# A change to a kernel

A Trainium2 kernel in raw Bass for eight cores. Each change is traced through the code before it is run; then its result is given, and at the end why.

## The inputs

From the reference program:

~~~python
kernel_name = 'mk_seq_preln_d1_jaxref_1024_73b811'
def setup_inputs(seed: int = 0):
    np.random.seed(seed)
    _w = jnp.asarray
    def _L0_attn_setup():
        import jax, jax.numpy as jnp
        import numpy as np
        B, S, D = (2, 2048, 1024)
        H, DH = (16, 64)
        WINDOW = 128
        key = jax.random.key(seed)
        k1, k2, k3 = jax.random.split(key, 3)
        x = jax.random.normal(k1, (B, S, D), dtype=jnp.float32)
        w_qkv = jax.random.normal(k2, (D, 3 * D), dtype=jnp.float32) * (1.0 / np.sqrt(D))
        w_out = jax.random.normal(k3, (D, D), dtype=jnp.float32) * (1.0 / np.sqrt(D))
        return {'x': x, 'w_qkv': w_qkv, 'w_out': w_out}
    _L0_attn_in = _L0_attn_setup()
    def _L0_ffn_setup():
        import jax, jax.numpy as jnp
        import numpy as np
        QB = 127.0
        EPS = 1e-05
        def _ste(x, q):
            return x + jax.lax.stop_gradient(q - x)
        def bitlinear(x, W, b):
            w_scale = jnp.clip(jnp.mean(jnp.abs(W)), EPS, None)
            Wq = _ste(W, jnp.clip(jnp.round(W / w_scale), -1.0, 1.0) * w_scale)
            x_scale = jnp.clip(jnp.max(jnp.abs(x), axis=-1, keepdims=True), EPS, None)
            xq = _ste(x, jnp.clip(jnp.round(x * (QB / x_scale)), -QB - 1.0, QB) * (x_scale / QB))
            return jnp.einsum('bnd,hd->bnh', xq, Wq) + b
        key = jax.random.key(seed)
        k0, k1, k2 = jax.random.split(key, 3)
        B, N, D = (8, 4096, 1024)
        H = int(D * 4.0)
        x = jax.random.normal(k0, (B, N, D), dtype=jnp.float32)
        W1 = jax.random.normal(k1, (H, D), dtype=jnp.float32) * 0.02
        b1 = jnp.zeros((H,), dtype=jnp.float32)
        W2 = jax.random.normal(k2, (D, H), dtype=jnp.float32) * 0.02
        b2 = jnp.zeros((D,), dtype=jnp.float32)
        return {'x': x, 'W1': W1, 'b1': b1, 'W2': W2, 'b2': b2}
    _L0_ffn_in = _L0_ffn_setup()
    _d = {
        "L0_attn_x": _L0_attn_in["x"],
        "L0_attn_w_qkv": _L0_attn_in["w_qkv"],
        "L0_attn_w_out": _L0_attn_in["w_out"],
        "L0_ffn_W1": _L0_ffn_in["W1"],
        "L0_ffn_b1": _L0_ffn_in["b1"],
        "L0_ffn_W2": _L0_ffn_in["W2"],
        "L0_ffn_b2": _L0_ffn_in["b2"],
    }
    _x0 = _d["L0_attn_x"]
    _d["L0_attn_x"] = jax.random.normal(jax.random.fold_in(jax.random.key(seed), 1), (16, 2048, 1024), dtype=_x0.dtype)
    del _x0
    return _d
~~~

## The kernel

This version passes the check below. Parts that the changes do not touch are left out, as marked.

~~~python
import numpy as np
import ml_dtypes
from contextlib import ExitStack
import concourse.bass as bass
import concourse.mybir as mybir
from concourse.bass_utils import run_bass_kernel_spmd
F32 = mybir.dt.float32
BF16 = mybir.dt.bfloat16
F16 = mybir.dt.float16
F8 = mybir.dt.float8e4
AF = mybir.ActivationFunctionType
ALU = mybir.AluOpType
AX = mybir.AxisListType
B, S, D = 16, 2048, 1024
NCORES = 8
SEQ_PC = B // NCORES
T = 128
TPS = S // T
DC = D // 128
HN, DH = 16, 64
HF = 4096
NEG = -1.0e9
RND = 1536.0
RNW = 192.0
BIG = 3.0e38
_SB_BASE = 16640
_SB_TOP = 229376
# ... lines 28 to 33 left out
def _build(nt):
    ntok = nt * T
    nstep = 4 * nt
    nc = bass.Bass("TRN2", target_bir_lowering=False)
    x_d = nc.dram_tensor("xc", [ntok, D], F32, kind="ExternalInput").ap()
    wqkv_d = nc.dram_tensor("wqkv", [D, 3 * D], F32, kind="ExternalInput").ap()
    wout_d = nc.dram_tensor("wout", [D, D], F32, kind="ExternalInput").ap()
    w1_d = nc.dram_tensor("w1t", [D, HF], F32, kind="ExternalInput").ap()
    w2_d = nc.dram_tensor("w2t", [HF, D], F32, kind="ExternalInput").ap()
    b1_d = nc.dram_tensor("b1", [HF], F32, kind="ExternalInput").ap()
    b2_d = nc.dram_tensor("b2", [D], F32, kind="ExternalInput").ap()
    identb_d = nc.dram_tensor("identb", [128, 128], BF16, kind="ExternalInput").ap()
    masks_d = nc.dram_tensor("masks", [128, 384], F32, kind="ExternalInput").ap()
    y_d = nc.dram_tensor("y", [ntok, D], F32, kind="ExternalOutput").ap()
    x1_d = nc.dram_tensor("x1sp", [ntok, D], F32, kind="Internal").ap()
# ... lines 49 to 56 left out
    identb = sb("identb", 128, BF16)
    masks = sb("masks", 384, F32)
# ... lines 59 to 68 left out
    fhc = [sb("fhc0", 8, F32), sb("fhc1", 8, F32)]
# ... lines 70 to 76 left out
    wqkv = sb("wqkv_sb", DC * 3 * D, BF16)
# ... lines 78 to 82 left out
    xlnT = [sb("xlnT%d" % i, D, BF16) for i in range(2)]
# ... lines 84 to 88 left out
    PT = [sb("PT%d" % i, D, BF16) for i in range(2)]
    attn = sb("attn", D, BF16)
    attnT = sb("attnT", D, BF16)
    stg = [sb("stg%d" % i, D, F32) for i in range(2)]
# ... lines 93 to 103 left out
    hb = [sb("hb%d" % i, 512, F32) for i in range(4)]
    assert cur[0] <= A1, cur[0]
    cur[0] = A1
    hq = sb("hq", HF, F16)
    hqT = sb("hqT", HF, BF16)
    assert cur[0] <= A2
    x1r = [xr[2], xr[3], xr[4], xr[0]]
    xcb = stg[0:2]
    xq = xln.bitcast(F16)
    xqT = xlnT[0]
    yb = msc
    b1q = sb("b1q", D, F32, at=tern_at)
    xqb = xln
    hqb = hq.bitcast(BF16)
    with ExitStack() as ctx:
        def ps(name, n, dt):
            return ctx.enter_context(nc.psum_tensor(name, [128, n], dt)).ap()
        sc = [ps("sc0", 512, F32), ps("sc1", 512, F32)]
        av = ps("av", 1024, F32)
        fb = [ps("f0", 512, F32), ps("f1", 512, F32)]
        tb = [ps("tA", 1024, BF16), ps("tB", 1024, BF16)]
        tbf = [tb[0].bitcast(F32), tb[1].bitcast(F32)]
        SEMS = []
        def sem(name):
            s = _Sem(name)
            s.h = ctx.enter_context(nc.semaphore(name))
            SEMS.append(s)
            return s
        ESEM = {"pe": sem("sP"), "dve": sem("sV"), "act": sem("sA"),
                "pool": sem("sG")}
        d_const = sem("dC")
        d_bias = [sem("dB%d" % i) for i in range(5)]
        d_xlnT = [sem("dU%d" % i) for i in range(2)]
        d_at = sem("dA")
        d_wst = [sem("dW%d" % i) for i in range(16)]
        d_x = [sem("dX%d" % i) for i in range(5)]
        d_stg = [sem("dS%d" % i) for i in range(6)]
        d_sp = [sem("dP%d" % i) for i in range(5)]
        d_x1 = [sem("dL%d" % i) for i in range(4)]
        d_y = [sem("dY%d" % i) for i in range(2)]
        d_xt = sem("dT")
        d_tq = [sem("dQ%d" % i) for i in range(4)]
        QUEUE = {"pe": [], "dve": [], "act": [], "pool": [], "sp": []}
        def op(q, fn, waits=(), sig=True):
            s = ESEM[q] if sig else None
            QUEUE[q].append(([w for w in waits if w is not None], fn, s, 1))
            if s is None:
                return None
            s.n += 1
            return (s, s.n)
        def dma(q, out, in_, s, waits=()):
            QUEUE[q].append((
                [w for w in waits if w is not None],
                lambda e: e.dma_start(out=out, in_=in_), s, 16))
            s.n += 16
            return (s, s.n)
        def dma_tr(out, in_, s, waits=()):
            o = out.rearrange("p (c k) -> p c k", c=8)
            QUEUE["sp"].append((
                [w for w in waits if w is not None],
                lambda e: e.dma_start_transpose(out=o, in_=in_), s, 16))
            s.n += 16
            return (s, s.n)
        def mm(out, lhsT, rhs, start, stop, waits=(), sig=False):
            return op("pe", lambda e: e.matmul(out=out, lhsT=lhsT, rhs=rhs,
                                               start=start, stop=stop),
                      waits, sig)
        def tr(out, in_, ident, waits=(), sig=False):
            return op("pe", lambda e: e.transpose(out=out, in_=in_,
                                                  identity=ident), waits, sig)
        def act(out, in_, func, waits=(), bias=None, scale=None, accum=None):
            kw = {}
            if bias is not None:
                kw["bias"] = bias
            if scale is not None:
                kw["scale"] = scale
            if accum is not None:
                kw["accum_out"] = accum
            return op("act", lambda e: e.activation(out=out, in_=in_, func=func,
                                                    **kw), waits)
        def ts(q, out, in0, s1, s2, op0, op1=None, waits=()):
            if op1 is None:
                return op(q, lambda e: e.tensor_scalar(
# ... lines 187 to 190 left out
        def tt(q, out, in0, in1, o, waits=()):
            return op(q, lambda e: e.tensor_tensor(out=out, in0=in0, in1=in1,
                                                   op=o), waits)
        def stt(out, in0, s, in1, op0, op1, waits=(), accum=None):
            if accum is None:
                return op("dve", lambda e: e.scalar_tensor_tensor(
                    out=out, in0=in0, scalar=s, in1=in1, op0=op0, op1=op1),
                    waits)
            return op("dve", lambda e: e.scalar_tensor_tensor(
                out=out, in0=in0, scalar=s, in1=in1, op0=op0, op1=op1,
                accum_out=accum), waits)
# ... lines 202 to 205 left out
        def recip(out, in_, waits=()):
            return op("dve", lambda e: e.reciprocal(out=out, in_=in_), waits)
        def vcopy(out, in_, waits=()):
            return op("dve", lambda e: e.tensor_copy(out=out, in_=in_), waits)
        def memset(q, ap_, val, waits=()):
            return op(q, lambda e: e.memset(ap_, val), waits)
        tk = {}
        def tok(*key):
            return tk.get(key if len(key) > 1 else key[0])
        tfree = [None, None]
        tturn = [0]
        def tbank():
            i = tturn[0]
            tturn[0] = 1 - i
            return i
        k1 = memset("pool", c_eps, 1e-5)
        k1 = memset("pool", c_rnd, RND)
        tk["konst"] = k1
        def load_x(t):
            s = t % 5
            tk["x", t] = dma("sp", xr[s], x_d[t * T:(t + 1) * T, :], d_x[s],
                             [tok("spill", t - 5), tok("sq", t - 5)])
# ... lines 228 to 240 left out
        npc = len(pieces)
        piece_ld = {}
        def piece_load(i):
            src, dst, key = pieces[i]
            piece_ld[i] = dma("sp", wst[i % 16], src, d_wst[i % 16],
                              [tok("cast", i - 16)])
        def piece_cast(i):
            src, dst, key = pieces[i]
            w = [piece_ld[i]]
            if i % 2 == 0:
                v = vcopy(dst, wst[i % 16], w)
                tk[key + ("v",)] = v
            else:
                v = act(dst, wst[i % 16], AF.Copy, w)
                tk[key + ("a",)] = v
            tk["cast", i] = v
        for i in range(8):
            piece_load(i)
            if i == 3:
                load_x(1)
        def ln1_stats(t):
            x = xr[t % 5]
            c = lnc[t % 2]
            a = None
            for h in range(2):
                a = op("dve", lambda e, o=c[:, 6 * h:6 * h + 6],
                       i=x[:, h * 512:(h + 1) * 512]: e.bn_stats(out=o, in_=i),
                       [tok("x", t), tok("xln", t - 2), tok("ln", t - 2)])
            tk["mv", t] = op("dve", lambda e: e.bn_aggr(
                out=c[:, 12:14], in_=c[:, 0:12]), [a])
        def ln1_rstd(t):
            c = lnc[t % 2]
            b = act(c[:, 14:15], c[:, 13:14], AF.Ln,
                    [tok("mv", t), tok("konst")], bias=c_eps)
            tk["ln", t] = act(c[:, 15:16], c[:, 14:15], AF.Exp, [b],
                              scale=-0.5)
        def ln1_nmr(t):
            c = lnc[t % 2]
            tk["nmr", t] = op("dve", lambda e: e.scalar_tensor_tensor(
                out=c[:, 16:17], in0=c[:, 12:13], scalar=-1.0,
                in1=c[:, 15:16], op0=ALU.mult, op1=ALU.mult), [tok("ln", t)])
        def xln_(t):
            c = lnc[t % 2]
            tk["xln", t] = ts("pool", xln, xr[t % 5], c[:, 15:16], c[:, 16:17],
                              ALU.mult, ALU.add,
                              [tok("nmr", t), tok("ln", t), tok("x", t),
                               tok("xlnT", t - 1)])
        def x_pe(t):
            b = tbank()
            for c in range(DC):
                tk["X", t] = tr(tb[b][:, c * 128:(c + 1) * 128],
                                xln[:, c * 128:(c + 1) * 128], identb,
                                [tok("xln", t), tfree[b], tok("cb")]
                                if c == 0 else (), sig=(c == DC - 1))
            tk["xlnT", t] = tfree[b] = act(xlnT[t % 2], tb[b], AF.Copy,
                                           [tok("X", t)])
        def x_tr(t):
            tk["xlnT", t] = dma_tr(xlnT[t % 2], xln, d_xlnT[t % 2],
                                   [tok("xln", t), tok("V", t - 2, 1)])
        ffree = [None, None]
        def qk_pe(t, g, half):
            p = None
            w = [tok("xlnT", t), ffree[half], tok("w", g, "v"),
                 tok("w", g, "a")]
            for pr in range(4):
                col = g * D + (half * 4 + pr) * 128
                for c in range(DC):
                    p = mm(fb[half][:, pr * 128:(pr + 1) * 128],
                           wqkv[:, c * 3 * D + col:c * 3 * D + col + 128],
                           xlnT[t % 2][:, c * 128:(c + 1) * 128],
                           c == 0, c == DC - 1, w, sig=(pr == 3 and c == 7))
                    w = ()
            tk["QK"[g], t, half] = p
        def qk_ev(t, g, half):
            if g == 0:
                dst = qT[t % 2][:, half * 512:(half + 1) * 512]
            else:
                o = (t % 3) * D + half * 512
                dst = kT[:, o:o + 512]
            ffree[half] = act(dst, fb[half], AF.Copy,
                              [tok("QK"[g], t, half),
                               tok("S", 4 * (t - 2) + 3)])
            tk["qT" if g == 0 else "kT", t, half] = ffree[half]
        def v_pe(t, half):
            w = [tok("xlnT", t), ffree[half], tok("w", 2, "v"),
                 tok("w", 2, "a")]
            p = None
            for c in range(DC):
                o = c * 3 * D + 2 * D + half * 512
                p = mm(fb[half], xlnT[t % 2][:, c * 128:(c + 1) * 128],
                       wqkv[:, o:o + 512], c == 0, c == DC - 1,
                       w if c == 0 else (), sig=(c == DC - 1))
            tk["V", t, half] = p
        def v_ev(t, half):
            ffree[half] = act(vh[t % 3][:, half * 512:(half + 1) * 512],
                              fb[half], AF.Copy,
                              [tok("V", t, half), tok("AV", 4 * (t - 2) + 3)])
            tk["vh", t, half] = ffree[half]
        kT4 = kT.rearrange("p (s r k) -> p s r k", s=3, r=8)
        def keys_of(t, pr, lo):
            if t % TPS == 0:
                return kT4[lo:lo + 64, t % 3, pr, :]
            s = t % 3
            if s == 0:
                return kT4[lo:lo + 64, 0:3:2, pr, :]
            return kT4[lo:lo + 64, s - 1:s + 1, pr, :]
        def s_pe(j):
            t, c = j // 4, j % 4
            n = 128 if t % TPS == 0 else 256
            w = [tok("qT", t, c // 2), tok("kT", t, c // 2), tok("TTR", j - 1)]
            p = None
            for pp in range(2):
                pr = 2 * c + pp
                for o in range(2):
                    p = mm(sc[o][:, pp * 256:pp * 256 + n],
                           qT[t % 2][64 * o:64 * o + 64,
                                     pr * 128:(pr + 1) * 128],
                           keys_of(t, pr, 64 * o), True, True, w,
                           sig=(pp == 1 and o == 1))
                    w = ()
            tk["S", j] = p
        def ttr(j):
            t, c = j // 4, j % 4
            first = t % TPS == 0
            n = 128 if first else 256
            if first:
                m = masks[:, 128:256]
            elif t % 3 == 0:
                m = masks[:, 128:384]
            else:
                m = masks[:, 0:256]
            v = None
            w = [tok("S", j), tok("cm"), tok("EXP", j - 2), tok("EXP", 4 * (t - 2) + 3)]
            for pp in range(2):
                for o in range(2):
                    hh = pp * 2 + o
                    col = 4 * c + hh
                    v = op("dve", lambda e, i=sc[o][:, pp * 256:pp * 256 + n],
                           u=msc[j % 2][:, hh * 256:hh * 256 + n],
                           a=cells[t % 2][:, col:col + 1]:
                           e.tensor_tensor_reduce(
                               out=u, in0=i, in1=m, scale=-0.125, scalar=BIG,
                               op0=ALU.add, op1=ALU.min, accum_out=a), w)
                    tk["ttr", j, hh] = v
                    w = ()
            tk["TTR", j] = v
        def ex(j, hh):
            t, c = j // 4, j % 4
            n = 128 if t % TPS == 0 else 256
            col = 4 * c + hh
            cl = cells[t % 2]
            v = act(probs[j % 2][:, hh * 256:hh * 256 + n],
                    msc[j % 2][:, hh * 256:hh * 256 + n], AF.Exp,
                    [tok("ttr", j, hh), tok("T", j - 2), tok("rcp", t - 2, 1)],
                    bias=cl[:, col:col + 1], scale=-1.0,
                    accum=cl[:, 16 + col:17 + col])
            if hh == 3:
                tk["EXP", j] = v
# ... lines 399 to 445 left out
        def norm(t, half):
            cl = cells[t % 2]
            a = recip(cl[:, 32 + 8 * half:40 + 8 * half],
                      cl[:, 16 + 8 * half:24 + 8 * half],
                      [tok("EXP", 4 * t + 2 * half + 1)])
            tk["rcp", t, half] = a
            r = cl[:, 32 + 8 * half:40 + 8 * half]
            tk["N", t, half] = tt(
                "dve",
                attn[:, half * 512:(half + 1) * 512].rearrange(
                    "p (h d) -> p h d", h=8),
                av[:, half * 512:(half + 1) * 512].rearrange(
                    "p (h d) -> p h d", h=8),
                r.unsqueeze(2).to_broadcast([128, 8, 64]), ALU.mult,
                [a, tok("AV", 4 * t + 2 * half + 1), tok("attnT", t - 1)])
        def at_tr(t):
            tk["attnT", t] = dma_tr(attnT, attn, d_at,
                                    [tok("N", t, 0), tok("N", t, 1),
                                     tok("O", t - 1, 1)])
        def o_pe(t, half, dst, free):
            w = [tok("attnT", t), free, tok("w", 3, "v"), tok("w", 3, "a")]
            p = None
            for c in range(DC):
                o = c * D + half * 512
                p = mm(dst, attnT[:, c * 128:(c + 1) * 128], wout[:, o:o + 512],
                       c == 0, c == DC - 1, w if c == 0 else (),
                       sig=(c == DC - 1))
            tk["O", t, half] = p
# ... lines 474 to 480 left out
        def ln2_sum(t):
# ... lines 482 to 484 left out
            tk["nmean", t] = ts("dve", nmean[:, t:t + 1],
                                rsum[:, 2 * t:2 * t + 1], -1.0 / D, None,
                                ALU.mult, waits=[a])
        def ln2_sq(t):
            tk["sq", t] = act(junk, xr[t % 5], AF.Square,
                              [tok("R", t, 0), tok("R", t, 1),
                               tok("nmean", t), tok("sq", t - 1)],
                              bias=nmean[:, t:t + 1],
                              accum=ssq[:, t:t + 1])
        def spill(t):
            tk["spill", t] = dma("pool", x1_d[t * T:(t + 1) * T, :], xr[t % 5],
                                 d_sp[t % 5],
                                 [tok("R", t, 0), tok("R", t, 1)])
# ... lines 498 to 512 left out
        task_ld = {}
        def task_src(kind, i):
            if kind in ("a1", "q1"):
                return w1_d[(i // 4) * 128:(i // 4 + 1) * 128,
                            (i % 4) * D:(i % 4 + 1) * D]
            return w2_d[i * 128:(i + 1) * 128, :]
        def slot(n):
            return n % 6 if n < 96 else n % 2
        last_user = {}
        prior = {}
        for n in range(ntask):
            prior[n] = last_user.get(slot(n))
            last_user[slot(n)] = n
        def task_load(n):
            kind, i = tasks[n]
            k = slot(n)
            task_ld[n] = dma("sp", stg[k], task_src(kind, i), d_stg[k],
                             [tok("task", prior[n]), tok("w", 3, "a"),
                              tok("w", 3, "v")])
        def scale_sum(g):
            tk["wsum", g] = red(wsc[:, 10 + g:11 + g],
                                absc[:, 32 * g:32 * g + 32],
                                ALU.add, [tok("absa", g), tok("absv", g)])
        def scale_pe(g):
            b = tbank()
            p = mm(tbf[b][:, 0:1], ones, wsc[:, 10 + g:11 + g], True, True,
                   [tok("wsum", g), tfree[b], tok("ones")], sig=True)
# ... lines 540 to 544 left out
            tk["thr", g] = ts("dve", wsc[:, o + 3:o + 4], wsc[:, o:o + 1],
                              1.0 / 127.0, None, ALU.mult, waits=[a])
        def task_pool(n):
            kind, i = tasks[n]
# ... lines 549 to 553 left out
        def task_run(n):
            kind, i = tasks[n]
            s = stg[slot(n)]
            g = 0 if kind[1] == "1" else 1
            if kind[0] == "a":
                a = absc[:, 32 * g + i:32 * g + i + 1]
                if i % 2 == 0:
                    v = red(a, s, ALU.add, [task_ld[n]], absv=True)
                    tk["absv", g] = v
                else:
                    v = act(s, s, AF.Abs, [task_ld[n]], accum=a)
                    tk["absa", g] = v
                tk["task", n] = v
            else:
                if g == 0:
                    o = (i // 4) * HF + (i % 4) * D
                    dst = W1q[:, o:o + D]
                else:
                    dst = W2q[:, i * D:(i + 1) * D]
                w = tern[i % 2]
                v = ts("dve", w, w, RNW + 1.0, RNW - 1.0, ALU.min, ALU.max,
                       [tok("task", n)])
                v = op("dve", lambda e: e.tensor_scalar(
                    out=dst, in0=w, scalar1=-RNW, scalar2=None, op0=ALU.add,
                    saturate=False),
                    [v, tok("w", 3, "a"), tok("w", 3, "v")]
                    + [tok("task", k) for k in range(90, 96) if g == 1])
                tk["ternq", i % 2] = v
                tk["wq", g] = v
# ... lines 583 to 589 left out
        def load_bias(i):
# ... lines 591 to 597 left out
            tk["b1", i] = dma("sp", b1s[i],
                              b1_d[i * D:(i + 1) * D].partition_broadcast(128),
                              d_bias[i], w)
        def front_pool(t, waits=()):
            tk["xc", t] = ts("pool", xcb[t % 2], x1r[t % 4], 1.0,
                             nmean[:, t:t + 1], ALU.mult, ALU.add,
                             waits=[tok("x1", t), tok("nmean", t),
                                    tok("xq", t - 2)] + list(waits))
        def add_bias(t):
            x = x1r[t % 4]
            tk["xbias", t] = tt("pool", x, x, b2b, ALU.add,
                                [tok("b2"), tok("xc", t)])
        def front_max(t):
            c = fqc[t % 2]
            a = red(c[:, 0:1], xcb[t % 2], ALU.max,
                    [tok("xc", t), tok("hb", t - 2, 7)], absv=True)
            a = ts("dve", c[:, 1:2], c[:, 0:1], rstd2[:, t:t + 1], 1e-5,
                   ALU.mult, ALU.max, [a, tok("rstd2", t)])
            r = recip(c[:, 2:3], c[:, 1:2], [a])
            r = ts("dve", c[:, 3:4], c[:, 2:3], rstd2[:, t:t + 1], 127.0,
                   ALU.mult, ALU.mult, [r])
            tk["sq1", t] = r
            tk["dq", t] = ts("dve", c[:, 4:5], c[:, 1:2], wsc[:, 3:4], None,
                             ALU.mult, waits=[a, tok("thr", 0)])
        def front_q(t):
            c = fqc[t % 2]
            a = ts("dve", xq, xcb[t % 2], c[:, 3:4], RND,
                   ALU.mult, ALU.add,
                   [tok("sq1", t), tok("xqT", t - 1) if t else tok("xlnT", nt - 1)])
            tk["xq", t] = ts("dve", xqb, xq, -RND, None, ALU.add, waits=[a])
        def xt(t):
            tk["xqT", t] = dma_tr(xqT, xqb, d_xt,
                                  [tok("xq", t), tok("W1", t - 1, 7),
                                   tok("V", nt - 2, 1)])
        ub = [sc[0], sc[1], fb[0], fb[1]]
        ufree = [None] * 4
        def ubank(t, u):
            return (2, 3, 2, 3, 2, 3, 0, 1)[u] if t == 0 else u % 4
        def w1_pe(t, u):
            b = ubank(t, u)
            w = [tok("xqT", t), ufree[b], tok("wq", 0)]
            p = None
            for c in range(DC):
                o = c * HF + u * 512
                p = mm(ub[b], xqT[:, c * 128:(c + 1) * 128],
                       W1q[:, o:o + 512], c == 0, c == DC - 1,
                       w if c == 0 else (), sig=(c == DC - 1))
            tk["W1", t, u] = p
        def pre_gelu(t, u):
            c = fqc[t % 2]
            b = ubank(t, u)
            tk["hb", t, u] = ufree[b] = stt(
                hb[u % 4], ub[b], c[:, 4:5], b1s[u // 2][:, (u % 2) * 512:(u % 2 + 1) * 512],
                ALU.mult, ALU.add,
                [tok("W1", t, u), tok("dq", t), tok("b1", u // 2),
                 tok("V", nt - 1, 1),
                 tok("gelu", t, u - 4) if u >= 4 else tok("gelu", t - 1, u + 4)])
        def gelu(t, u):
            tk["gelu", t, u] = act(
                hbuf[:, u * 512:(u + 1) * 512], hb[u % 4], AF.Gelu,
                [tok("hb", t, u), tok("V", nt - 1, 1), tok("hmax", t - 1, u // 2),
                 tok("rnd", t - 1, u // 2)])
        def hmax(t, r):
            tk["hmax", t, r] = red(
                fhc[t % 2][:, r:r + 1], hbuf[:, r * 1024:(r + 1) * 1024],
                ALU.max, [tok("gelu", t, 2 * r + 1), tok("out", t - 2)],
                absv=True)
        def fh(t):
# ... lines 666 to 669 left out
            tk["fh", t] = ts("dve", c[:, 6:7], c[:, 5:6], 127.0, None,
                             ALU.mult, waits=[r])
            tk["s2", t] = ts("dve", c[:, 7:8], c[:, 4:5], wsc[:, 8:9], None,
                             ALU.mult, waits=[a, tok("thr", 1)])
        def rnd(t, r):
            tk["rnd", t, r] = act(
                hq[:, r * 1024:(r + 1) * 1024],
                hbuf[:, r * 1024:(r + 1) * 1024], AF.Identity,
                [tok("fh", t), tok("hqT", t - 1, r), tok("O", nt - 1, 1)],
                bias=c_rnd, scale=fhc[t % 2][:, 6:7])
        def unoff(t, r):
            tk["hq", t, r] = ts("dve", hqb[:, r * 1024:(r + 1) * 1024],
                                hq[:, r * 1024:(r + 1) * 1024], -RND, None,
                                ALU.add, waits=[tok("rnd", t, r)])
        def tq(t, r):
            tk["hqT", t, r] = dma_tr(hqT[:, r * 1024:(r + 1) * 1024],
                                     hqb[:, r * 1024:(r + 1) * 1024], d_tq[r],
                                     [tok("hq", t, r), tok("W2", t - 1)])
        def w2_pe(t, k0, k1):
            p = None
            for k in range(k0, k1):
                w = []
                if k == 0:
                    w = [tok("out", t - 1), tok("wq", 1)]
                if k % 8 == 0:
                    w = w + [tok("hqT", t, k // 8)]
                for n in range(2):
                    p = mm(av[:, n * 512:(n + 1) * 512],
                           hqT[:, k * 128:(k + 1) * 128],
                           W2q[:, k * D + n * 512:k * D + (n + 1) * 512],
                           k == 0, k == 31, w, sig=(k == 31 and n == 1))
                    w = ()
            if k1 == 32:
                tk["W2", t] = p
        def out(t):
            tk["out", t] = stt(yb[t % 2], av, fhc[t % 2][:, 7:8], x1r[t % 4],
                               ALU.mult, ALU.add,
                               [tok("W2", t), tok("s2", t), tok("xbias", t),
                                tok("y", t - 2), tok("EXP", nstep - 1)])
            tk["y", t] = dma("sp", y_d[t * T:(t + 1) * T, :], yb[t % 2],
                             d_y[t % 2], [tok("out", t)])
        ln1_stats(0)
        ln1_rstd(0)
        ln1_nmr(0)
        xln_(0)
        x_pe(0)
        for i in range(8, 12):
            piece_load(i)
        dma("sp", masks, masks_d, d_const, [tk["cb"]])
        tk["cm"] = (d_const, d_const.n)
        for i in range(8):
            piece_cast(i)
        ln1_stats(1)
        ln1_rstd(1)
        ln1_nmr(1)
        xln_(1)
        x_pe(1)
        for i in range(12, 24):
            piece_load(i)
            if i == 15:
                load_x(2)
        load_x(3)
        for i in range(8, 16):
            piece_cast(i)
        for g in range(2):
            for h in range(2):
                qk_pe(0, g, h)
                qk_ev(0, g, h)
        for i in range(24, npc):
            piece_load(i)
        for i in range(16, 24):
            piece_cast(i)
        s_pe(0)
        ttr(0)
        for h in range(2):
            v_pe(0, h)
            v_ev(0, h)
        for hh in range(4):
            ex(0, hh)
        load_x(4)
        at_step = [[] for _ in range(nstep)]
        n = 0
        for j in range(4, nstep):
            k = 1
            if j < 40 and j % 3 == 0:
                k = 2
            elif 40 <= j < 80 and j % 8 == 5:
                k = 2
            for _ in range(k):
                if n < ntask:
                    at_step[j].append(n)
                    n += 1
        assert n == ntask
        assert max(j for j in range(nstep) if at_step[j]) <= nstep - 10
        step_of = {n: j for j in range(nstep) for n in at_step[j]}
        sum_step = {step_of[31] + 1: 0, step_of[91] + 1: 1}
        to_load = list(range(ntask))
        def fill(t, c, h):
            last = t + 1 == nt
            if c == 2 and t >= 1:
                def res():
                    ffree[h] = resid(t - 1, h, fb[h])
                return (lambda: o_pe(t - 1, h, fb[h], ffree[h])), res
            if c == 2:
                return None, None
            if not last:
                if c < 2:
                    return ((lambda: qk_pe(t + 1, c, h)),
                            (lambda: qk_ev(t + 1, c, h)))
                return (lambda: v_pe(t + 1, h)), (lambda: v_ev(t + 1, h))
            u = {0: 0, 1: 2, 3: 4}[c] + h
            def mms():
                ufree[2 + h] = ffree[h]
                w1_pe(0, u)
            def ev():
# ... lines 785 to 789 left out
        for j in range(nstep):
            t, c = j // 4, j % 4
            f1, e1 = fill(t, c, 0)
            f2, e2 = fill(t, c, 1)
            nxt = j + 1 < nstep
            mine = at_step[j]
            late = t == nt - 1
            if j == 3:
                tk["ones"] = memset("pool", ones, 1.0,
                                    [tok("w", 3, "a"), tok("w", 3, "v")])
            while j >= 2 and to_load and (prior[to_load[0]] is None or
                               tok("task", prior[to_load[0]]) is not None):
                task_load(to_load.pop(0))
            for n in at_step[j + 1] if nxt else ():
                if tasks[n][0][0] == "q":
                    task_pool(n)
            if c == 1 and 2 <= t and t + 3 < nt:
                load_x(t + 3)
            if nxt:
                s_pe(j + 1)
                ttr(j + 1)
            if prev_ev is not None:
                prev_ev()
            if c == 3 and t >= 1:
                ln2_sum(t - 1)
                spill(t - 1)
            if nxt:
                ex(j + 1, 0)
                ex(j + 1, 1)
            if c == 0 and t >= 2:
                ln2_sq(t - 2)
            if c == 2 and t + 2 < nt:
                ln1_rstd(t + 2)
            if f1 is not None:
                f1()
                e1() if c != 2 and not late else None
            for n in mine:
                if tasks[n][0][0] == "a":
                    task_run(n)
            if c == 1:
                for n in mine:
                    if tasks[n][0][0] == "q":
# ... lines 832 to 835 left out
            if j >= 1:
                av_pe(j - 1)
            if c == 0 and t >= 1:
                norm(t - 1, 1)
                at_tr(t - 1)
            if c == 2 and f1 is not None:
                e1()
            if c == 2:
                norm(t, 0)
                if t + 2 < nt:
                    ln1_nmr(t + 2)
                    xln_(t + 2)
                    x_tr(t + 2)
            t_pe(j)
            pt_ev(j, on_act=((c == 2 and any(tasks[n][0][0] == "q"
                                             for n in mine))
                             or (late and c < 2)))
            if late and c != 2:
                e1()
            if f2 is not None:
                f2()
            prev_ev = e2
            if c != 1:
                for n in mine:
                    if tasks[n][0][0] == "q":
                        task_run(n)
            if c == 1 and t + 2 < nt:
                ln1_stats(t + 2)
            if j in sum_step:
                scale_sum(sum_step[j])
            if j - 1 in sum_step:
                scale_pe(sum_step[j - 1])
            if j < 2:
                for i in range(24 + 4 * j, 28 + 4 * j):
                    piece_cast(i)
            if t == nt - 3 and c == 3:
                load_x1(0)
                load_bias(0)
            if t == nt - 2:
                if c == 0:
                    ln2_rstd(0, nt - 4)
                    front_pool(0, [tok("task", n) for n in
                                   range(ntask - 2, ntask)])
                if c == 1:
# ... lines 880 to 888 left out
            if late:
                if c == 1:
                    load_x1(2)
                if c == 2:
                    for u in range(4):
                        gelu(0, u)
                if c == 3:
                    front_max(1)
                    front_q(1)
        ufree[0] = ufree[1] = tok("TTR", nstep - 1)
        lt = nt - 1
        av_pe(nstep - 1)
        for u in (4, 5):
            pre_gelu(0, u)
        norm(lt, 1)
        at_tr(lt)
        for u in (6, 7):
            w1_pe(0, u)
            pre_gelu(0, u)
        xt(1)
        hmax(0, 0)
        hmax(0, 1)
        for u in range(4, 8):
            gelu(0, u)
        hmax(0, 2)
        hmax(0, 3)
        fh(0)
        for h in range(2):
            o_pe(lt, h, av[:, h * 512:(h + 1) * 512], tok("N", lt, 1))
        for r in range(4):
            rnd(0, r)
        for u in range(4):
            w1_pe(1, u)
            pre_gelu(1, u)
# ... lines 923 to 927 left out
        for h in range(2):
            resid(lt, h, av[:, h * 512:(h + 1) * 512])
        ln2_sum(lt)
        for t in (lt - 1, lt):
            ln2_sq(t)
        spill(lt)
        tk["out", -1] = tok("R", lt, 1)
        add_bias(0)
        add_bias(1)
        front_pool(2)
        add_bias(2)
        for it in range(nt):
            if it >= 1:
                for r in range(4):
                    tq(it, r)
                out(it - 1)
            if it + 3 < nt:
                load_x1(it + 3)
            if it + 1 < nt:
                for u in range(8):
# ... lines 948 to 951 left out
                    if u % 2 == 1 and u >= 3:
                        hmax(it + 1, u // 2 - 1)
                hmax(it + 1, 3)
                fh(it + 1)
                for r in range(4):
                    rnd(it + 1, r)
                    unoff(it + 1, r)
            if it == 1:
                ln2_rstd(nt - 4, nt)
            if it == 0:
                front_max(2)
                front_q(2)
            if it + 2 < nt:
                xt(it + 2)
                if it + 3 < nt:
                    front_pool(it + 3)
                    add_bias(it + 3)
                    front_max(it + 3)
                    front_q(it + 3)
            w2_pe(it, 0, 32)
        out(nt - 1)
        QUEUE["sp"].append(([tok("y", nt - 2), tok("y", nt - 1)], None, None, 0))
        def run(q):
            def body(eng):
                seen = {}
                for waits, fn, s, amt in QUEUE[q]:
                    for ws, val in waits:
                        if val > 0 and seen.get(ws.name, 0) < val:
                            eng.wait_ge(ws.h, val)
                            seen[ws.name] = val
                    if fn is None:
                        continue
                    ins = fn(eng)
                    if s is not None:
                        ins.then_inc(s.h, amt)
# ... lines 987 to 996 left out
    identb = np.eye(128, dtype=ml_dtypes.bfloat16)
# ... lines 998 to 1001 left out
    masks = np.concatenate([m_prev, m_cur, m_prev], axis=1)
    return identb, np.ascontiguousarray(masks)
_NC_CACHE = {}
# ... lines 1005 to 1007 left out
    wqkv = np.ascontiguousarray(np.asarray(L0_attn_w_qkv, dtype=np.float32))
# ... lines 1009 to 1013 left out
    identb, masks = _consts()
    nt = SEQ_PC * TPS
    if nt not in _NC_CACHE:
# ... lines 1017 to 1031 left out
~~~

## The check

Each version is built for the chip and then run in the instruction-level simulator with its race detector on. The run must end, and the outputs must be finite and agree with the reference within bounds. A version can fail by a data race, a semaphore race, a deadlock, NaN or inf, wrong values, a read of memory that it has not written, or a refusal by the build. The simulator fills memory that was never written with NaN and refuses most reads of bytes that still belong to an earlier tile.

## Change 1, to the kernel above

~~~diff
--- before.py
+++ after.py
@@ -110,7 +110,7 @@
     x1r = [xr[2], xr[3], xr[4], xr[0]]
     xcb = stg[0:2]
     xq = xln.bitcast(F16)
-    xqT = xlnT[0]
+    xqT = xlnT
     yb = msc
     b1q = sb("b1q", D, F32, at=tern_at)
     xqb = xln
@@ -141,7 +141,7 @@
         d_sp = [sem("dP%d" % i) for i in range(5)]
         d_x1 = [sem("dL%d" % i) for i in range(4)]
         d_y = [sem("dY%d" % i) for i in range(2)]
-        d_xt = sem("dT")
+        d_xt = [sem("dT%d" % i) for i in range(2)]
         d_tq = [sem("dQ%d" % i) for i in range(4)]
         QUEUE = {"pe": [], "dve": [], "act": [], "pool": [], "sp": []}
         def op(q, fn, waits=(), sig=True):
@@ -258,6 +258,10 @@
             piece_load(i)
             if i == 3:
                 load_x(1)
+        dma("sp", masks, masks_d, d_const, [tk["cb"]])
+        tk["cm"] = (d_const, d_const.n)
+        for i in range(8, 16):
+            piece_load(i)
         def ln1_stats(t):
             x = xr[t % 5]
             c = lnc[t % 2]
@@ -293,7 +297,7 @@
                                 [tok("xln", t), tfree[b], tok("cb")]
                                 if c == 0 else (), sig=(c == DC - 1))
             tk["xlnT", t] = tfree[b] = act(xlnT[t % 2], tb[b], AF.Copy,
-                                           [tok("X", t)])
+                                           [tok("X", t), tok("V", t - 2, 1)])
         def x_tr(t):
             tk["xlnT", t] = dma_tr(xlnT[t % 2], xln, d_xlnT[t % 2],
                                    [tok("xln", t), tok("V", t - 2, 1)])
@@ -331,6 +335,16 @@
                        wqkv[:, o:o + 512], c == 0, c == DC - 1,
                        w if c == 0 else (), sig=(c == DC - 1))
             tk["V", t, half] = p
+        def v_pe_first(t):
+            w = [tok("xlnT", t), ffree[0], ffree[1]]
+            for c in range(DC):
+                for half in range(2):
+                    o = c * 3 * D + 2 * D + half * 512
+                    tk["V", t, half] = mm(
+                        fb[half], xlnT[t % 2][:, c * 128:(c + 1) * 128],
+                        wqkv[:, o:o + 512], c == 0, c == DC - 1,
+                        w + [tok("cast", 16 + c)], sig=(c == DC - 1))
+                    w = []
         def v_ev(t, half):
             ffree[half] = act(vh[t % 3][:, half * 512:(half + 1) * 512],
                               fb[half], AF.Copy,
@@ -458,6 +472,16 @@
                     "p (h d) -> p h d", h=8),
                 r.unsqueeze(2).to_broadcast([128, 8, 64]), ALU.mult,
                 [a, tok("AV", 4 * t + 2 * half + 1), tok("attnT", t - 1)])
+        def at_pe(t):
+            b = tbank()
+            for c in range(DC):
+                tk["AT", t] = tr(tb[b][:, c * 128:(c + 1) * 128],
+                                 attn[:, c * 128:(c + 1) * 128], identb,
+                                 [tok("N", t, 0), tok("N", t, 1), tfree[b]]
+                                 if c == 0 else (), sig=(c == DC - 1))
+            tk["attnT", t] = tfree[b] = act(attnT, tb[b], AF.Copy,
+                                            [tok("AT", t),
+                                             tok("O", t - 1, 1)])
         def at_tr(t):
             tk["attnT", t] = dma_tr(attnT, attn, d_at,
                                     [tok("N", t, 0), tok("N", t, 1),
@@ -526,7 +550,7 @@
         def task_load(n):
             kind, i = tasks[n]
             k = slot(n)
-            task_ld[n] = dma("sp", stg[k], task_src(kind, i), d_stg[k],
+            task_ld[n] = dma("pool", stg[k], task_src(kind, i), d_stg[k],
                              [tok("task", prior[n]), tok("w", 3, "a"),
                               tok("w", 3, "v")])
         def scale_sum(g):
@@ -626,9 +650,9 @@
                    [tok("sq1", t), tok("xqT", t - 1) if t else tok("xlnT", nt - 1)])
             tk["xq", t] = ts("dve", xqb, xq, -RND, None, ALU.add, waits=[a])
         def xt(t):
-            tk["xqT", t] = dma_tr(xqT, xqb, d_xt,
-                                  [tok("xq", t), tok("W1", t - 1, 7),
-                                   tok("V", nt - 2, 1)])
+            w = tok("W1", t - 2, 7) if t >= 2 else tok("V", nt - 2 + t, 1)
+            tk["xqT", t] = dma_tr(xqT[t % 2], xqb, d_xt[t % 2],
+                                  [tok("xq", t), w])
         ub = [sc[0], sc[1], fb[0], fb[1]]
         ufree = [None] * 4
         def ubank(t, u):
@@ -639,7 +663,7 @@
             p = None
             for c in range(DC):
                 o = c * HF + u * 512
-                p = mm(ub[b], xqT[:, c * 128:(c + 1) * 128],
+                p = mm(ub[b], xqT[t % 2][:, c * 128:(c + 1) * 128],
                        W1q[:, o:o + 512], c == 0, c == DC - 1,
                        w if c == 0 else (), sig=(c == DC - 1))
             tk["W1", t, u] = p
@@ -684,76 +708,84 @@
         def tq(t, r):
             tk["hqT", t, r] = dma_tr(hqT[:, r * 1024:(r + 1) * 1024],
                                      hqb[:, r * 1024:(r + 1) * 1024], d_tq[r],
-                                     [tok("hq", t, r), tok("W2", t - 1)])
-        def w2_pe(t, k0, k1):
-            p = None
-            for k in range(k0, k1):
+                                     [tok("hq", t, r), tok("W2", t - 1, r)])
+        def w2_pe(t, halves):
+            for k in range(32):
                 w = []
                 if k == 0:
-                    w = [tok("out", t - 1), tok("wq", 1)]
+                    w = [tok("out", t - 1, 0), tok("out", t - 1, 1),
+                         tok("wq", 1)]
                 if k % 8 == 0:
                     w = w + [tok("hqT", t, k // 8)]
-                for n in range(2):
+                for n in halves:
                     p = mm(av[:, n * 512:(n + 1) * 512],
                            hqT[:, k * 128:(k + 1) * 128],
                            W2q[:, k * D + n * 512:k * D + (n + 1) * 512],
-                           k == 0, k == 31, w, sig=(k == 31 and n == 1))
+                           k == 0, k == 31, w,
+                           sig=(k % 8 == 7 and n == halves[-1]))
                     w = ()
-            if k1 == 32:
-                tk["W2", t] = p
-        def out(t):
-            tk["out", t] = stt(yb[t % 2], av, fhc[t % 2][:, 7:8], x1r[t % 4],
-                               ALU.mult, ALU.add,
-                               [tok("W2", t), tok("s2", t), tok("xbias", t),
-                                tok("y", t - 2), tok("EXP", nstep - 1)])
-            tk["y", t] = dma("sp", y_d[t * T:(t + 1) * T, :], yb[t % 2],
-                             d_y[t % 2], [tok("out", t)])
+                if k % 8 == 7:
+                    tk["W2", t, k // 8] = p
+            for n in halves:
+                tk["W2n", t, n] = p
+        def out(t, half=None):
+            lo, hi = (0, D) if half is None else (half * 512, half * 512 + 512)
+            v = stt(yb[t % 2][:, lo:hi], av[:, lo:hi], fhc[t % 2][:, 7:8],
+                    x1r[t % 4][:, lo:hi], ALU.mult, ALU.add,
+                    [tok("W2n", t, hi // 512 - 1), tok("s2", t),
+                     tok("xbias", t), tok("y", t - 2), tok("EXP", nstep - 1)])
+            tk["out", t] = tk["out", t, 0] = tk["out", t, 1] = v
+            s = d_y[t % 2] if half != 1 else d_y[1 - t % 2]
+            tk["y", t] = dma("sp", y_d[t * T:(t + 1) * T, lo:hi],
+                             yb[t % 2][:, lo:hi], s,
+                             [v, tok("y", t - 1) if half == 1 else None])
+            tk["yh", t, half] = tk["y", t]
         ln1_stats(0)
         ln1_rstd(0)
         ln1_nmr(0)
         xln_(0)
         x_pe(0)
-        for i in range(8, 12):
-            piece_load(i)
-        dma("sp", masks, masks_d, d_const, [tk["cb"]])
-        tk["cm"] = (d_const, d_const.n)
-        for i in range(8):
+        for i in range(4):
             piece_cast(i)
         ln1_stats(1)
         ln1_rstd(1)
         ln1_nmr(1)
         xln_(1)
+        for i in range(4, 8):
+            piece_cast(i)
         x_pe(1)
-        for i in range(12, 24):
+        for i in range(16, 24):
             piece_load(i)
-            if i == 15:
-                load_x(2)
-        load_x(3)
-        for i in range(8, 16):
-            piece_cast(i)
-        for g in range(2):
-            for h in range(2):
-                qk_pe(0, g, h)
-                qk_ev(0, g, h)
+        load_x(2)
         for i in range(24, npc):
             piece_load(i)
-        for i in range(16, 24):
-            piece_cast(i)
-        s_pe(0)
-        ttr(0)
-        for h in range(2):
-            v_pe(0, h)
-            v_ev(0, h)
+        load_x(3)
+        load_x(4)
+        nxt_cast = 8
+        for t, g in ((0, 0), (1, 0), (0, 1), (1, 1)):
+            for h in range(2):
+                qk_pe(t, g, h)
+            for h in range(2):
+                for i in range(nxt_cast, nxt_cast + 2):
+                    piece_cast(i)
+                nxt_cast += 2
+                qk_ev(t, g, h)
+            if (t, g) == (0, 1):
+                s_pe(0)
+                ttr(0)
+        assert nxt_cast == 24
         for hh in range(4):
             ex(0, hh)
-        load_x(4)
+        v_pe_first(0)
+        for h in range(2):
+            v_ev(0, h)
         at_step = [[] for _ in range(nstep)]
         n = 0
-        for j in range(4, nstep):
+        for j in range(7, nstep):
             k = 1
-            if j < 40 and j % 3 == 0:
+            if j < 43 and j % 3 == 0:
                 k = 2
-            elif 40 <= j < 80 and j % 8 == 5:
+            elif 43 <= j < 80 and j % 6 == 5:
                 k = 2
             for _ in range(k):
                 if n < ntask:
@@ -766,12 +798,14 @@
         to_load = list(range(ntask))
         def fill(t, c, h):
             last = t + 1 == nt
+            if t == 0:
+                if c == 0:
+                    return (lambda: v_pe(1, h)), (lambda: v_ev(1, h))
+                return None, None
             if c == 2 and t >= 1:
                 def res():
                     ffree[h] = resid(t - 1, h, fb[h])
                 return (lambda: o_pe(t - 1, h, fb[h], ffree[h])), res
-            if c == 2:
-                return None, None
             if not last:
                 if c < 2:
                     return ((lambda: qk_pe(t + 1, c, h)),
@@ -794,15 +828,15 @@
             nxt = j + 1 < nstep
             mine = at_step[j]
             late = t == nt - 1
-            if j == 3:
+            if j == 5:
                 tk["ones"] = memset("pool", ones, 1.0,
                                     [tok("w", 3, "a"), tok("w", 3, "v")])
-            while j >= 2 and to_load and (prior[to_load[0]] is None or
-                               tok("task", prior[to_load[0]]) is not None):
-                task_load(to_load.pop(0))
             for n in at_step[j + 1] if nxt else ():
                 if tasks[n][0][0] == "q":
                     task_pool(n)
+            while j >= 5 and to_load and (prior[to_load[0]] is None or
+                               tok("task", prior[to_load[0]]) is not None):
+                task_load(to_load.pop(0))
             if c == 1 and 2 <= t and t + 3 < nt:
                 load_x(t + 3)
             if nxt:
@@ -818,11 +852,14 @@
                 ex(j + 1, 1)
             if c == 0 and t >= 2:
                 ln2_sq(t - 2)
-            if c == 2 and t + 2 < nt:
+            if c == (2 if t else 1) and t + 2 < nt:
                 ln1_rstd(t + 2)
+            if j == 2:
+                x_pe(2)
             if f1 is not None:
                 f1()
-                e1() if c != 2 and not late else None
+                if c != 2 and not late:
+                    e1()
             for n in mine:
                 if tasks[n][0][0] == "a":
                     task_run(n)
@@ -842,10 +879,13 @@
                 e1()
             if c == 2:
                 norm(t, 0)
-                if t + 2 < nt:
+                if 1 <= t and t + 2 < nt:
                     ln1_nmr(t + 2)
                     xln_(t + 2)
                     x_tr(t + 2)
+            if j == 1:
+                ln1_nmr(2)
+                xln_(2)
             t_pe(j)
             pt_ev(j, on_act=((c == 2 and any(tasks[n][0][0] == "q"
                                              for n in mine))
@@ -859,14 +899,14 @@
                 for n in mine:
                     if tasks[n][0][0] == "q":
                         task_run(n)
-            if c == 1 and t + 2 < nt:
+            if c == (1 if t else 0) and t + 2 < nt:
                 ln1_stats(t + 2)
             if j in sum_step:
                 scale_sum(sum_step[j])
             if j - 1 in sum_step:
                 scale_pe(sum_step[j - 1])
-            if j < 2:
-                for i in range(24 + 4 * j, 28 + 4 * j):
+            if 1 <= j <= 4:
+                for i in range(22 + 2 * j, 24 + 2 * j):
                     piece_cast(i)
             if t == nt - 3 and c == 3:
                 load_x1(0)
@@ -892,20 +932,21 @@
                 if c == 2:
                     for u in range(4):
                         gelu(0, u)
+                    front_pool(2)
                 if c == 3:
                     front_max(1)
                     front_q(1)
+                    xt(1)
         ufree[0] = ufree[1] = tok("TTR", nstep - 1)
         lt = nt - 1
         av_pe(nstep - 1)
         for u in (4, 5):
             pre_gelu(0, u)
         norm(lt, 1)
-        at_tr(lt)
         for u in (6, 7):
             w1_pe(0, u)
             pre_gelu(0, u)
-        xt(1)
+        at_pe(lt)
         hmax(0, 0)
         hmax(0, 1)
         for u in range(4, 8):
@@ -913,6 +954,9 @@
         hmax(0, 2)
         hmax(0, 3)
         fh(0)
+        front_max(2)
+        front_q(2)
+        xt(2)
         for h in range(2):
             o_pe(lt, h, av[:, h * 512:(h + 1) * 512], tok("N", lt, 1))
         for r in range(4):
@@ -931,10 +975,10 @@
         for t in (lt - 1, lt):
             ln2_sq(t)
         spill(lt)
-        tk["out", -1] = tok("R", lt, 1)
+        tk["out", -1, 0] = tok("R", lt, 0)
+        tk["out", -1, 1] = tok("R", lt, 1)
         add_bias(0)
         add_bias(1)
-        front_pool(2)
         add_bias(2)
         for it in range(nt):
             if it >= 1:
@@ -958,19 +1002,22 @@
                     unoff(it + 1, r)
             if it == 1:
                 ln2_rstd(nt - 4, nt)
-            if it == 0:
-                front_max(2)
-                front_q(2)
-            if it + 2 < nt:
+            if it + 2 < nt and it >= 1:
                 xt(it + 2)
-                if it + 3 < nt:
-                    front_pool(it + 3)
-                    add_bias(it + 3)
-                    front_max(it + 3)
-                    front_q(it + 3)
-            w2_pe(it, 0, 32)
-        out(nt - 1)
-        QUEUE["sp"].append(([tok("y", nt - 2), tok("y", nt - 1)], None, None, 0))
+            if it + 3 < nt:
+                front_pool(it + 3)
+                add_bias(it + 3)
+                front_max(it + 3)
+                front_q(it + 3)
+            if it + 1 < nt:
+                w2_pe(it, (0, 1))
+            else:
+                w2_pe(it, (0,))
+                w2_pe(it, (1,))
+        for half in range(2):
+            out(nt - 1, half)
+        QUEUE["sp"].append(([tok("y", nt - 2), tok("yh", nt - 1, 0),
+                             tok("yh", nt - 1, 1)], None, None, 0))
         def run(q):
             def body(eng):
                 seen = {}
~~~

### Trace

1. Hunks, in order.
- `xqT` becomes the pair `xlnT`, and `d_xt` becomes two semaphores.
- The `masks` load (`d_const`) and `piece_load(8..15)` move ahead of LN1.
- The `x_pe` evacuation gains a wait on `V(t-2,1)`.
- New: `v_pe_first` (banks `fb[0]`, `fb[1]`) and `at_pe` (`tb`, `attn`, `attnT`).
- `task_load` goes to the pool queue.
- `xt` and `w1_pe` index `xqT[t % 2]`.
- `tq`, `w2_pe` and `out` use the tokens `W2(t,r)`, `W2n(t,n)`, `out(t,half)` and `yh`; the last tile is split in halves.
- The prologue is reordered: casts 0..7, loads 16..23, `load_x(2)`, loads 24..npc, `load_x(3)`, `load_x(4)`, then casts from 8 inside the QK loop.
- The schedule of tasks, `ones`, LN1 of tile 2 and casts 24..31 shifts.
- `front_pool(2)`, `front_max(2)`, `front_q(2)`, `xt(1)` and `xt(2)` move earlier.

2. `xqT` pair. With nt = 32, `xt(0)` writes `xlnT[0]` and waits `V(30,1)`. `xt(1)` writes `xlnT[1]` and waits `V(31,1)`. `xt(2)` writes `xlnT[0]` and waits `W1(0,7)`, recorded by the `for u in (6, 7)` loop before it. A middle trip, `xt(17)`, waits `W1(15,7)`. The last readers are covered: V comes after QK on the in-order PE, and its signal closes that tile. `x_pe(2)` writes `xlnT[0]` after `V(0,1)`, set by `v_pe_first(0)`. All closed.

3. Masks. The DMA waits `tk["cb"]`, so its increment of `d_const` follows the first one. The definition of `cb` is in left-out lines. The printed lines between the old and new places do not set it, so it exists already.

4. Prologue staging. `wst` has 16 slots, and piece i uses slot i % 16 with semaphore `d_wst[i % 16]`. `piece_load(i)` waits `[tok("cast", i - 16)]`. `tok` is `tk.get(...)`, evaluated when `piece_load` is called, and `dma` drops a `None`. The protection therefore exists only if `piece_cast(i - 16)` has already been called in Python.
- Loads 0..15 use fresh slots; `cast(i-16)` is rightly absent.
- Loads 16..23 need casts 0..7. `for i in range(4)` and `for i in range(4, 8)` both stand before them, so load 16 waits cast 0 and load 23 waits cast 7. Good.
- Loads 24..npc: the old prologue ran `for i in range(8, 16): piece_cast(i)` before this loop. That block is removed. Casts begin again at `nxt_cast = 8`, below the loop.

Is npc above 24? The loop over `range(22 + 2 * j, 24 + 2 * j)` for j = 1..4 casts 24..31, and each cast reads `piece_ld[i]`, so loads 24..31 exist.

By hand, `piece_load(24)` is called with slot 8 and `tok("cast", 8)` = None, giving an empty wait list. `piece_load(25)` has slot 9 and also no wait. `piece_load(31)` has slot 15, again with none.

5. Does something else order load 24 after cast 8? The SP queue before it holds load 23, which waits cast 7 on ACT, then `load_x(2)`, whose tokens `spill(-3)` and `sq(-3)` are None. SP has thus observed casts 0..7 only. Cast 8 is a `vcopy` on DVE, placed behind the QK group (0,0) in code. Its wait is `piece_ld[8]`, that is `d_wst[8] >= 16`. Neither SP's earlier waits nor anything it issues observes cast 8. For slot 9, cast 9 runs on ACT after the `x_pe(1)` copy, which needs `xln_(1)` and eight transposes, while SP needs only cast 7, placed ahead of that copy. Load 25 can well write `wst[9]` while or before cast 9 reads it.

6. Are the two writes ordered at least? Load 8 and load 24 both write `wst[8]` from SP, and nothing waits for load 8 before load 24 is issued. The Trainium skill's DMA page states that two DMAs on one queue are not ordered in completion and that only the full semaphore count is. So there is a write-write pair and a read-write pair on the same bytes, for each of slots 8..15. The semaphore also suffers: cast 8 waits for 16, while load 24's increments, unordered with load 8's, can help to reach it. If data of piece 24 (a `wout` piece) lands early, a `wqkv` piece would take wrong weights as well.

7. Later casts. Casts 24..31 wait `d_wst` at 32, which needs both loads. Their reads are satisfied but do not repair casts 8..15. The QK loop casts 8..11, 12..15, 16..19, 20..23, ending at 24 as asserted. `v_pe_first` waits `cast(16+c)` for each c, and each exists.

8. `w2_pe`. The signal falls at k = 7, 15, 23, 31 on the last half. `tq(t,r)` waits `W2(t-1,r)`, whose matmuls read just that quarter of `hqT`. On the last tile, `out(31,0)` reads bank 0 of `av` after `W2n(31,0)`, while PE writes the other bank. Different banks do not collide, so this holds.

9. Output semaphores. `out(31,0)` uses `d_y[1]` after `y(29)`. `out(31,1)` uses `d_y[0]` and waits `y(30)`. The final SP wait covers both halves. Closed.

10. `at_pe(31)` reads `attn` after both N tokens, takes a bank with `tfree[b]`, and its copy waits `O(30,1)`. Whether `tfree` is kept by `pt_ev` is in left-out lines. Output and input are both BF16, which is legal for a transpose.

11. Tail order. `front_q(2)` waits `xqT(1)`, set by `xt(1)` inside the main loop. `front_pool(2)` waits `xq(0)` and `x1(2)`; the waits of `load_x1` are left out. `front_max(2)` overwrites `fqc[0]` after `hb(0,7)`. No cycle appears in the printed lines.

12. Weighing. The reuse of staging slots 8..15 has no wait on any schedule, because the token is looked up before it is set. The same lines give a semaphore ambiguity, but the plain fact is DMA writes into `wst[8..15]` unordered with the reads by casts 8..15 and with the earlier loads. A race detector is expected to stop on that near the start, before any value is compared. The forecast is a data race, with a semaphore race as the nearest alternative label.

Verdict before the run: it fails with a data race (chance of passing: 4 in 100).

### Result

The version failed with a data race.

~~~text
RaceCondition: Single-core race (core 0)
WRITE(wst8_70) without proper synchronization with prior op WRITE(wst8_70) that updates dW8 to 16, but this WRITE only waited on dW8 >= 0. Both are SDMA packets (numbered per (queue, engine) ring, over the whole run, in the order their producers registered them): prior is packets on HWDGE queue of SP (qSPDynamicHW) engines 0,1,2,3,4,5,6,7,8,9,10,11,12,13,14,15 (#12 on engine 0); current is packets on HWDGE queue of SP (qSPDynamicHW) engines 0,1,2,3,4,5,6,7,8,9,10,11,12,13,14,15 (#29 on engine 0): same ring (engine 0), but no packet from #12 up to (not including) #29 carries DMB or WB, and a bi [cut]
Prior Instruction I-20349 :  SP DMACopy out=[dt.float32@wst8_70_set:[[1024, 128], [1, 1024]]] in=[dt.float32@wqkv_set+1024:[[3072, 128], [1, 1024]]] queue=qSPDynamicHW mode=Copy oob_is_err=True cce_op=AluOpType.bypass single_packet=False ant_dge_precooked=True  update:S[dW8]+=16
Current Instruction I-20374 :  SP DMACopy out=[dt.float32@wst8_70_set:[[1024, 128], [1, 1024]]] in=[dt.float32@wout_set:[[1024, 128], [1, 1024]]] queue=qSPDynamicHW mode=Copy oob_is_err=True cce_op=AluOpType.bypass single_packet=False ant_dge_precooked=True  update:S[dW8]+=16
~~~

## Trying a fix

Steps 4 to 6 found this: `I-20349` is load 8 and `I-20374` is load 24, both into `wst[8]` (`wst8_70`), the second with `dW8 >= 0` because `tok("cast", 8)` was still unset. Loads must follow casts 8..15 in code order.

~~~diff
--- before.py
+++ after.py
@@ -758,6 +758,4 @@
             piece_load(i)
         load_x(2)
-        for i in range(24, npc):
-            piece_load(i)
         load_x(3)
         load_x(4)
@@ -769,4 +767,6 @@
                 for i in range(nxt_cast, nxt_cast + 2):
                     piece_cast(i)
+                    if i + 16 < npc:
+                        piece_load(i + 16)
                 nxt_cast += 2
                 qk_ev(t, g, h)
~~~

Each load from 24 on is now created right after the cast 16 earlier, so its wait names that cast, which itself waited for the older load at 16. Loads 8..15 precede them on SP, so no cycle arises, and casts 24..31 come later. The loop covers every piece if `npc` is at most 40; 32 is likely. The main risk is a second fault in the moved tail, whose `load_x1` waits are left out. Chance of passing: 77 in 100.

The patched version passed the check.

The run bears out the cause: with each load created after the cast that frees its slot, the race is gone. It is a cure in the simulator; the patched version was not run on a chip. Each wait that it adds is one that slot reuse needs, and it gives up queueing loads 24 and up before the QK loop; they now also follow `load_x(3)` and `load_x(4)`. That `npc` is 32 was a guess at left-out lines.

## Why change 1 failed

A wait protects only if its token exists when the instruction is queued, and queue order does not replace it: the Trainium skill's DMA page says that DMAs on one queue are not ordered in completion, and that only the full semaphore count shows that the data has landed.

In the passing kernel the block casting 8..15 stood before the loads from 24 on, so each waited for a cast that had itself waited for the older load.

On a chip. Load 24 may overwrite `wst[8]` before cast 8 reads it, and late or mixed writes could corrupt `wqkv` or `wout` weights (not run).

The trace in hindsight. Step 4 decided it, by finding that the token is unset when the load is queued; step 6 then foresaw the write-write pair that the check reported. The read race of step 5 and the count ambiguity of step 6 on `d_wst` were not reported; both follow from the same missing wait, and the patched version has neither. Its pass is also consistent with the closures of steps 2, 3, 8, 9, 10 and 11, though no run tested those hunks alone. Steps 3, 10 and 11 leaned on left-out lines: where `cb` is set, `pt_ev` for `tfree`, and `load_x1`.

To carry over. When code is reordered in a builder that looks up wait tokens as it queues each instruction and drops missing ones, check for every reused buffer that the call recording the token still comes before the call that asks for it, unless another wait orders the two.
